# A change to a kernel

A Trainium2 kernel in Tile. Each change is traced through the code before it is run; then its result is given, and at the end why.

## The inputs

The reference program's inputs, by name, type and shape:

~~~text
L0_attn_x: float32 [4, 512, 128]
L0_attn_Wq: float32 [128, 128]
L0_attn_Wk: float32 [128, 128]
L0_attn_Wv: float32 [128, 128]
L0_attn_Wp: float32 [128, 128]
L0_attn_bp: float32 [128]
L0_attn_conv_w: float32 [128, 3]
L0_attn_conv_b: float32 [128]
L0_ffn_Wqkv: float32 [6, 128, 3072]
L0_ffn_q_scale: float32 [6, 64]
L0_ffn_k_scale: float32 [6, 64]
L0_ffn_Wo: float32 [6, 1024, 128]
L0_ffn_ln_g: float32 [6, 128]
L0_ffn_ln_b: float32 [6, 128]
L0_ffn_W1: float32 [6, 128, 682]
L0_ffn_b1: float32 [6, 682]
L0_ffn_W2: float32 [6, 341, 128]
L0_ffn_b2: float32 [6, 128]
L1_attn_Wq: float32 [128, 128]
L1_attn_Wk: float32 [128, 128]
L1_attn_Wv: float32 [128, 128]
L1_attn_Wo: float32 [128, 128]
L1_attn_alibi_slopes: float32 [16]
L1_attn_power: float32 [1]
L1_ffn_w_gate: int32 [384, 128]
L1_ffn_w_up: int32 [384, 128]
L1_ffn_w_down: int32 [128, 384]
~~~

## The kernel

This version passes the check below. Parts that the changes do not touch are left out, as marked.

~~~python
from contextlib import ExitStack
from itertools import cycle
import concourse.bass as bass
import concourse.tile as tile
from concourse import mybir
from concourse.masks import make_identity
from concourse._compat import with_exitstack
F32 = mybir.dt.float32
I32 = mybir.dt.int32
BF16 = mybir.dt.bfloat16
AF = mybir.ActivationFunctionType
ALU = mybir.AluOpType
AX = mybir.AxisListType
PSUM = bass.MemoryType.PSUM
P = 128
NB, S, D = 4, 512, 128
DEPTH = 6
H0, DH0 = 16, 64
INNER = H0 * DH0
DIN = int(D * 4 * 2 / 3)
HCH = ((0, 128), (128, 128), (256, DIN - 256))
WIN = 32
KW = 2 * WIN
H1, DH1 = 16, 8
VA = DH1 + 1
HID = 384
@with_exitstack
def sandwich(ctx: ExitStack, tc: tile.TileContext, a: dict, out: bass.AP):
    nc = tc.nc
    const = ctx.enter_context(tc.tile_pool(name="const", bufs=1))
    stream = ctx.enter_context(tc.tile_pool(name="stream", bufs=1))
    ident = const.tile([P, P], F32, name="ident")
    make_identity(nc, ident)
    mean_w = const.tile([P, P], F32, name="mean_w")
    nc.vector.memset(mean_w, 1.0 / D)
    eps = const.tile([P, 1], F32, name="eps")
    nc.vector.memset(eps, 1e-5)
    def load(pool, name, src, dtype=F32, **kw):
        t = pool.tile(list(src.shape), dtype, name=name, **kw)
        nc.sync.dma_start(out=t, in_=src)
        return t
    cent = load(const, "cent", a["cent"])
    x = [stream.tile([P, S], F32, name=f"x{b}") for b in range(NB)]
    for b in range(NB):
        nc.sync.dma_start(out=x[b], in_=a["x"][:, b * S : (b + 1) * S])
    SETS = {
# ... lines 47 to 49 left out
    NOSYNC = mybir.DependencyInfo(mybir.DependencyClass.NoSync, mybir.DependencyReason.DATA)
    phase = {"set": None, "load": None, "used": [], "kept": False}
    def table_act(out, in_, func, **kw):
        if SETS[func] != phase["set"]:
            load_set = nc.scalar.preload_act_table_set(SETS[func])
            for name in () if phase["kept"] else phase["used"]:
                tc.add_manual_dep(load_set.ins, name, NOSYNC, reason="table phase")
            phase.update(set=SETS[func], load=load_set.ins.name, used=[])
        done = nc.scalar.activation(out, in_, func, **kw)
        if not phase["kept"]:
            tc.add_manual_dep(done.ins, phase["load"], NOSYNC, reason="table phase")
        phase["used"].append(done.ins.name)
    def layernorm(work, mm, src, tag="ln_xc"):
        pm = mm.tile([P, S], F32, tag="mm", name="ln_pm")
        nc.tensor.matmul(pm, lhsT=mean_w, rhs=src, start=True, stop=True)
        xc = work.tile([P, S], F32, tag=tag, name="ln_xc")
        nc.vector.tensor_tensor(xc, src, pm, ALU.subtract)
        sd = work.tile([P, S], F32, tag="ln_sd", name="ln_sd")
        nc.scalar.activation(sd, xc, AF.Square)
        pv = mm.tile([P, S], F32, tag="mm", name="ln_pv")
        nc.tensor.matmul(pv, lhsT=mean_w, rhs=sd, start=True, stop=True)
        table_act(sd, pv, AF.Ln, bias=eps)
        table_act(sd, sd, AF.Exp, scale=-0.5)
        return xc, sd
    def add_normed(work, mm, xb, y, tag="ln_xc"):
        xc, r = layernorm(work, mm, y, tag)
        nc.vector.tensor_tensor(xc, xc, r, ALU.mult)
        nc.gpsimd.tensor_tensor(xb, xb, xc, ALU.add)
    stack = ctx.enter_context(ExitStack())
    cp = stack.enter_context(tc.tile_pool(name="f0c", bufs=1))
    wp = stack.enter_context(tc.tile_pool(name="f0w", bufs=2))
    ws = {}
    def loaded(i, n, src, **kw):
        ws[i][n] = load(wp, f"{n}_{i}", src, tag=n, **kw)
    def load_qkv(i, hf, n):
        if n == 0:
            ws.setdefault(i, {})["qkv", hf] = wp.tile(
                [P, 3 * S], F32, tag=f"wqkv{hf}", name=f"wqkv{hf}_{i}"
            )
        at = slice(n * S, (n + 1) * S)
        nc.sync.dma_start(out=ws[i]["qkv", hf][:, at], in_=a["f0_wqkv"][i, hf][:, at])
    def rotary(i, n):
        tab = ws[i][f"tab{n}"]
        nc.gpsimd.tensor_tensor(
            tab, tab, ws[i]["qks"][:, n].unsqueeze(1).unsqueeze(1).to_broadcast([P, 4, 2, DH0]),
            ALU.mult,
        )
    halves = (
        (slice(0, 64), slice(WIN, WIN + S)), (slice(64, P), slice(WIN + 1, WIN + S + 1))
    )
    cur = slice(WIN, WIN + S)
    z = [cp.tile([P, WIN + S + 1], F32, name=f"z{b}") for b in range(NB)]
    with tc.tile_pool(name="a0w", bufs=1) as awp, tc.tile_pool(name="a0", bufs=4) as work, \
            tc.tile_pool(name="a0mm", bufs=8, space=PSUM) as mm:
        wq = load(awp, "wq", a["a0_wq"])
        wkv = load(awp, "wkv", a["a0_wkv"])
        par = load(awp, "par", a["a0_par"])
        headmask = load(awp, "headmask", a["headmask"])
        wo = load(awp, "wo", a["a0_wp"])
        bp, cw, cb = par[:, 0:1], par[:, 1:4], par[:, 4:5]
        mask_f = load(awp, "mask_f", a["mask"])
        for hf in range(2):
            for n in range(3):
                load_qkv(0, hf, n)
        loaded(0, "qks", a["f0_qks"][0], bufs=1)
        for n in range(2):
            loaded(0, f"tab{n}", a["rot"][:, n])
            rotary(0, n)
        loaded(0, "wo", a["f0_wo"][0])
        for n in ("par", "w1", "w2"):
            loaded(0, n, a[f"f0_{n}"][0])
        mask = cp.tile([P, 2, 4 * KW], BF16, name="mask")
        nc.gpsimd.tensor_copy(mask, mask_f)
        identb = cp.tile([P, P], BF16, name="identb")
        nc.gpsimd.tensor_copy(identb, ident)
        mean_c = cp.tile([P, 1], F32, name="mean_c")
        nc.gpsimd.memset(mean_c, 1.0 / D)
        mhalf = cp.tile([P, 4], F32, name="mhalf")
        nc.gpsimd.memset(mhalf, -0.5)
        three = cp.tile([P, 1], F32, name="three")
        nc.gpsimd.memset(three, 3.0)
        for b in range(NB):
            nc.gpsimd.memset(z[b][:, 0 : WIN + 1], 0.0)
        def bank():
            return mm.tile([P, S], F32, tag="mm", name="pm")
        def tile_of(n, tag=None):
            return work.tile([P, S], F32, tag=tag or n, name=n)
        def spread(pc):
            sd = tile_of("sd")
            nc.scalar.activation(sd, pc, AF.Square)
            yield
            pv = bank()
            nc.tensor.matmul(pv, lhsT=mean_w, rhs=sd, start=True, stop=True)
            table_act(sd, pv, AF.Ln, bias=eps)
            table_act(sd, sd, AF.Exp, scale=-0.5)
            yield
            return sd
        def linear(b):
            for _ in range(2 * b):
                yield
            pc = bank()
            nc.tensor.matmul(pc, lhsT=cent, rhs=x[b], start=True, stop=True)
            r = yield from spread(pc)
            xn = tile_of("xn")
            nc.vector.tensor_tensor(xn, pc, r, ALU.mult)
# ... lines 155 to 157 left out
            for h in range(2):
                pk = bank().rearrange("p (t d) -> p t d", d=2 * D)
                for t in range(2):
# ... lines 161 to 163 left out
                    )
                pkv.append(pk)
            yield
            qT, kt = tile_of("qT"), work.tile([P, 4, D], F32, name="kt")
            eq, ek = tile_of("eq"), work.tile([P, 4, D], F32, name="ek")
            nc.vector.tensor_scalar_min(eq, pq, 0.0)
            table_act(eq, eq, AF.Exp)
            vt = work.tile([P, 4, D + 1], F32, name="vt")
# ... lines 172 to 193 left out
            kv = work.tile([P, D], F32, name="kv")
            nc.vector.tensor_tensor(kv, headmask, pst[:, 0:D], ALU.mult)
            ks = work.tile([P, D], F32, name="ks")
# ... lines 197 to 204 left out
            table_act(den, den, AF.Ln)
            table_act(den, den, AF.Exp, scale=-1.0)
            nc.vector.scalar_tensor_tensor(
                loc[:, 1:S], xn[:, 0 : S - 1], cw[:, 0:1], loc[:, 1:S], ALU.mult, ALU.add
# ... lines 209 to 217 left out
            nc.tensor.matmul(po, lhsT=wo, rhs=loc, start=True, stop=True)
            y = tile_of("y", "qT")
            nc.scalar.activation(y, po, AF.Identity, bias=bp)
            yield
            pc = bank()
            nc.tensor.matmul(pc, lhsT=cent, rhs=y, start=True, stop=True)
            r = yield from spread(pc)
            nc.vector.tensor_tensor(y, pc, r, ALU.mult)
            nc.vector.tensor_tensor(x[b], x[b], y, ALU.add)
            yield
            pc = bank()
            nc.tensor.matmul(pc, lhsT=cent, rhs=x[b], start=True, stop=True)
            r = yield from spread(pc)
            for rows, cols in halves:
                nc.vector.tensor_tensor(z[b][rows, cols], pc[rows, :], r[rows, :], ALU.mult)
        phase["kept"] = True
        with tc.manual_schedule():
            going = [linear(b) for b in range(NB)]
            while going:
                going = [g for g in going if next(g, going) is not going]
        phase["kept"] = False
    with tc.tile_pool(name="f0", bufs=2) as work, \
            tc.tile_pool(name="f0mm", bufs=4, space=PSUM) as mm, \
            tc.tile_pool(name="f0sc", bufs=1, space=PSUM) as scp, \
            tc.tile_pool(name="f0py", bufs=1, space=PSUM) as pyp, \
            tc.tile_pool(name="f0av", bufs=1, space=PSUM) as avp:
        steps = [(i, b, hf) for i in range(DEPTH) for b in range(NB) for hf in range(2)]
        LAST = 4 * len(steps)
        proj = {}
        def project(k, j):
            i, b, hf = steps[k]
            n, t = divmod(j, 4)
            if j == 0:
                proj[k] = {
                    "ss": work.tile([P, 2, 4, 8], F32, name="ss"), "r": {}, "sq": {}, "t12": {}
                }
            pp = mm.tile([P, S], F32, tag="mm", name="pp")
            nc.tensor.matmul(
                pp, lhsT=z[b][:, WIN + t * P : WIN + (t + 1) * P],
                rhs=ws[i]["qkv", hf][:, n * S : (n + 1) * S], start=True, stop=True,
            )
            proj[k]["pp"] = pp
        def rotate(k, j):
            i = steps[k][0]
            o, (n, t) = proj[k], divmod(j, 4)
            t12 = o["t12"][j] = work.tile([P, 2, 8, DH0], F32, name="t12")
            nc.vector.tensor_tensor(
                t12,
                o["pp"].rearrange("p (h d) -> p h d", d=DH0).unsqueeze(1)
                .to_broadcast([P, 2, 8, DH0]),
                ws[i][f"tab{n}"][:, t].unsqueeze(2).to_broadcast([P, 2, 8, DH0]),
                ALU.mult,
            )
            sq = o["sq"][j] = work.tile([P, S], F32, tag="ln_sd", name="sq")
            nc.scalar.activation(sq, o["pp"], AF.Square)
        def rotated(k, j):
            o, (n, t) = proj[k], divmod(j, 4)
            r = o["r"][j] = work.tile([P, 8, 2, 32], F32, tag="r", bufs=10, name="r")
            t12 = o["t12"].pop(j)
            t1 = t12[:, 0].rearrange("p h (s d) -> p h s d", d=32)
            t2 = t12[:, 1].rearrange("p h (s d) -> p h s d", d=32)
            nc.gpsimd.tensor_tensor(r, t1, t2[:, :, ::-1, :], ALU.add)
        def squared(k, j):
            o, (n, t) = proj[k], divmod(j, 4)
            nc.vector.tensor_reduce(
                o["ss"][:, n, t, :], o["sq"].pop(j).rearrange("p (h d) -> p h d", d=DH0), AX.X,
                ALU.add,
            )
        def norms(k):
            o = proj[k]
            rn = o["rn"] = work.tile([P, 2, 4, 8], F32, name="rn")
            table_act(rn, o["ss"], AF.Ln)
            table_act(rn, rn, AF.Exp, scale=-0.5)
        def refined(k):
            o, flat = proj[k], "p n t h -> p (n t h)"
            y, ss = o["rn"].rearrange(flat), o["ss"].rearrange(flat)
            tn = work.tile([P, 2 * 4 * 8], F32, name="tn")
            nc.gpsimd.tensor_tensor(tn, y, y, ALU.mult)
            nc.gpsimd.tensor_tensor(tn, tn, ss, ALU.mult)
            nc.gpsimd.tensor_tensor(tn, tn, three.to_broadcast([P, 2 * 4 * 8]), ALU.subtract)
            nc.gpsimd.tensor_tensor(tn, tn, mhalf[:, 0:1].to_broadcast([P, 2 * 4 * 8]), ALU.mult)
            nc.gpsimd.tensor_tensor(y, y, tn, ALU.mult)
        def normed(k, t):
            o = proj[k]
            v = o["r"][4 + t].rearrange("p h s d -> p h (s d)")
            nc.gpsimd.tensor_tensor(
                v, v, o["rn"][:, 1, t].unsqueeze(2).to_broadcast([P, 8, DH0]), ALU.mult
            )
        def turn_qk(k, j):
            o, (n, t) = proj[k], divmod(j, 4)
            if j == 0:
                o["qT"] = work.tile([P, 4, S], F32, name="qT")
            if j == 4:
                o["kT"] = work.tile([P, 4, WIN + S], F32, name="kT")
                nc.gpsimd.memset(o["kT"][:, :, 0:WIN], 0.0)
            flat = o["r"].pop(j).rearrange("p h s d -> p (h s d)")
            tp = mm.tile([P, 4, P], F32, tag="mm", name="tp")
            for p in range(4):
                nc.tensor.transpose(tp[:, p, :], flat[:, p * P : (p + 1) * P], ident)
            at = t * P + (WIN if n else 0)
            nc.scalar.copy(o["kT" if n else "qT"][:, :, at : at + P], tp)
        def value(k, t, copy):
            i, b, hf = steps[k]
            o = proj[k]
            if t == 0:
                o["vn"] = work.tile([P, 4, S], F32, name="vn")
            pv = mm.tile([P, S], F32, tag="mm", name="pv")
            nc.tensor.matmul(
                pv, lhsT=z[b][:, WIN + t * P : WIN + (t + 1) * P],
                rhs=ws[i]["qkv", hf][:, 2 * S :], start=True, stop=True,
            )
            copy(o["vn"][:, t, :], pv)
            if t == 3:
                vn = o["vn"]
                ve = work.tile([P, 4, S], F32, name="ve")
                nc.sync.dma_start(out=ve[0:96], in_=vn[0:96])
                nc.sync.dma_start(out=ve[96:P, 1:4], in_=vn[96:P, 0:3])
                nc.sync.dma_start(out=ve[96:P, 0], in_=vn[96:P, 3])
                o["vs"] = (ve, vn)
        def score(k, p):
            o = proj[k]
            sc = scp.tile([P, 2, S], F32, tag="sc", name="sc")
            scores = o["sc"] = sc[:, :, 0 : 4 * KW].rearrange("p e (j k) -> p e j k", k=KW)
            for w in range(4):
                for e in range(2):
                    rows = slice(64 * e, 64 * e + 64)
                    nc.tensor.matmul(
                        sc[32 * w : 32 * w + 32, e, 0 : 4 * KW],
                        lhsT=identb[rows, 64 * e : 64 * e + 32], rhs=mask[rows, int(w == 0)],
                        start=True, stop=False, skip_group_check=True,
                    )
            for j in range(4):
                for w in range(4):
                    q0 = j * P + w * WIN
                    for e in range(2):
                        rows = slice(64 * e, 64 * e + 64)
                        nc.tensor.matmul(
                            scores[32 * w : 32 * w + 32, e, j, :],
                            lhsT=o["qT"][rows, p, q0 : q0 + WIN],
                            rhs=o["kT"][rows, p, q0 : q0 + KW],
                            start=False, stop=True, skip_group_check=True,
                        )
            raw = sc[:, 0, 4 * KW : 4 * KW + 8].rearrange("p (e j) -> p e j", e=2)
            nc.vector.tensor_reduce(raw, scores, AX.X, ALU.max, negate=True)
            top = o["top"] = work.tile([P, 2, 4], F32, name="top")
            o["rq"] = o["rn"][:, 0, :, 2 * p : 2 * p + 2]
            nc.vector.tensor_tensor(top, raw, o["rq"].rearrange("p j e -> p e j"), ALU.mult)
            o["pr"] = work.tile([P, 2, 4, KW], F32, name="pr")
            o["den"] = work.tile([P, 2, 4], F32, name="den")
        def exponentials(k, e):
            o = proj[k]
            for j in range(4):
                table_act(
                    o["pr"][:, e, j, :], o["sc"][:, e, j, :], AF.Exp,
                    bias=o["top"][:, e, j : j + 1], scale=o["rq"][:, j, e : e + 1],
                    accum_out=o["den"][:, e, j : j + 1],
                )
        def normalise(k):
            o = proj[k]
            nc.vector.reciprocal(o["den"], o["den"])
            nc.gpsimd.tensor_tensor(
                o["pr"], o["pr"], o["den"].unsqueeze(3).to_broadcast([P, 2, 4, KW]), ALU.mult
            )
            return o["pr"]
        turns = []
        for n in range(3):
            t = cp.tile([P, 2, 2, 8, 32], F32, name=f"pT{n}")
            nc.vector.memset(t, 0.0)
            turns.append(t)
        turns = cycle(turns)
        def by_key(pr):
            blocks = work.tile([P, 2, 8, 32], F32, name="blocks")
            nc.vector.transpose(
                blocks.rearrange("p b n q -> p n b q"),
                pr.rearrange("p e j (b q) -> p (e j) b q", q=32),
            )
            pT = next(turns)
            for c in range(2):
                for half in range(2):
                    r = 64 * c + 32 * half
                    for b in range(2):
                        row = (r + 32 * b - 32) % P
                        nc.sync.dma_start(out=pT[row : row + 32, c, half], in_=blocks[r : r + 32, b])
            return pT
        def weighted(k, p, pT):
            vs = proj[k]["vs"]
            av = avp.tile([P, S], F32, name="av")
            for j in range(4):
                for c in range(2):
                    q0 = j * P + c * 64
                    for e in range(2):
                        nc.tensor.matmul(
                            av[64 * e : 64 * e + 64, q0 : q0 + 64],
                            lhsT=vs[c][:, j, (2 * p + e) * DH0 : (2 * p + e + 1) * DH0],
                            rhs=pT[:, c, :, 4 * e + j, :], start=True, stop=True,
                        )
            return av
        def output(i, c, t, py):
            nc.tensor.matmul(py, lhsT=ws[i]["wo"][:, c, :], rhs=t, start=(c == 0), stop=(c == 7))
        ff = {}
        LATE = (3, 4, 5, 6, 7, 7, 8, 9, 10, 11, 12, 13, 14)
        def ff_part(i, b, part):
            w, zb = ws[i], z[b]
            if part == 1:
                for rows, cols in halves:
                    nc.vector.tensor_tensor(
                        zb[rows, cols], zb[rows, cols], ff["py"][rows, :], ALU.add
                    )
            elif part == 2:
                pt = mm.tile([P, 4, P], F32, tag="mm", name="pt")
                for t in range(4):
                    nc.tensor.transpose(
                        pt[:, t, :], zb[:, WIN + t * P : WIN + (t + 1) * P], ident
                    )
                ff["xt"] = work.tile([P, 4, P], F32, tag="xt", bufs=1, name="xt")
                nc.scalar.copy(ff["xt"], pt)
            elif part == 3:
                st = work.tile([P, 4, 6], F32, tag="st", bufs=1, name="st")
                ff["mv"] = mv = work.tile([P, 4, 2], F32, tag="mv", bufs=1, name="mv")
                for t in range(4):
                    nc.vector.bn_stats(out=st[:, t, :], in_=ff["xt"][:, t, :])
                for t in range(4):
                    nc.vector.bn_aggr(out=mv[:, t, :], in_=st[:, t, :])
                rs = ff["rs"] = work.tile([P, 4], F32, name="rs")
                nc.vector.tensor_scalar_add(rs, mv[:, :, 1], 1e-5)
                nc.gpsimd.tensor_tensor(rs, rs, mhalf, ALU.pow)
            elif part == 4:
                xt, mean = ff["xt"], ff["mv"][:, :, 0:1]
                nc.gpsimd.tensor_tensor(xt, xt, mean.to_broadcast([P, 4, P]), ALU.subtract)
                rs = ff["rs"].unsqueeze(2)
                nc.gpsimd.tensor_tensor(xt, xt, rs.to_broadcast([P, 4, P]), ALU.mult)
            elif part == 5:
                px = mm.tile([P, 4, P], F32, tag="mm", name="px")
                for t in range(4):
                    nc.tensor.transpose(px[:, t, :], ff["xt"][:, t, :], ident)
                ff["xg"] = work.tile([P, S], F32, tag="xg", bufs=1, name="xg")
                nc.scalar.activation(
                    ff["xg"], px.rearrange("p t c -> p (t c)"), AF.Identity,
                    bias=w["par"][:, 5:6], scale=w["par"][:, 4:5],
                )
            elif part == 6:
                ff["gl"] = []
                for c, (h0, m) in enumerate(HCH):
                    pg = mm.tile([P, S], F32, tag="mm", name="pg")
                    nc.tensor.matmul(
                        pg[:m], lhsT=w["w1"][:, DIN + h0 : DIN + h0 + m], rhs=ff["xg"],
                        start=True, stop=True,
                    )
                    gl = work.tile([P, S], F32, tag="gl", bufs=3, name="gl")
                    table_act(gl[:m], pg[:m], AF.Gelu, bias=w["par"][:m, 10 + c : 11 + c])
                    ff["gl"].append(gl)
            elif part in (7, 8):
                for c in ((0,), (1, 2))[part - 7]:
                    h0, m = HCH[c]
                    pa = mm.tile([P, S], F32, tag="mm", name="pa")
                    nc.tensor.matmul(
                        pa[:m], lhsT=w["w1"][:, h0 : h0 + m], rhs=ff["xg"], start=True, stop=True
                    )
                    gl = ff["gl"][c]
                    nc.vector.scalar_tensor_tensor(
                        gl[:m], pa[:m], w["par"][:m, 7 + c : 8 + c], gl[:m], ALU.add, ALU.mult
                    )
            else:
                py = mm.tile([P, S], F32, tag="mm", name="py")
                for c, (_, m) in enumerate(HCH):
                    nc.tensor.matmul(
                        py, lhsT=w["w2"][:m, c, :], rhs=ff["gl"][c][:m, :],
                        start=(c == 0), stop=(c == 2),
                    )
# ... lines 487 to 492 left out
        def residual(b, part):
            if not res:
                t = wp.tile([P, 3 * S], F32, tag="wqkv0", name="res")
                res.update(y=t[:, 0:S], sd=t[:, S : 2 * S])
            y, sd = res["y"], res["sd"]
            if part == 1:
                for rows, cols in halves:
                    nc.gpsimd.tensor_copy(y[rows, :], z[b][rows, cols])
            elif part == 2:
                pc = mm.tile([P, S], F32, tag="mm", name="pc")
                nc.tensor.matmul(pc, lhsT=cent, rhs=y, start=True, stop=True)
                nc.scalar.activation(sd, pc, AF.Square)
                nc.vector.tensor_copy(y, pc)
            elif part == 3:
                pv = mm.tile([P, S], F32, tag="mm", name="pv")
                nc.tensor.matmul(pv, lhsT=mean_w, rhs=sd, start=True, stop=True)
                table_act(sd, pv, AF.Ln, bias=eps)
                table_act(sd, sd, AF.Exp, scale=-0.5)
            elif part == 4:
                nc.vector.tensor_tensor(y, y, sd, ALU.mult)
                nc.gpsimd.tensor_tensor(x[b], x[b], y, ALU.add)
        def inside(s, ahead):
            k, q = divmod(s + ahead, 4)
            return (k, q) if 0 <= k < len(steps) else None
        def parts(s, some):
            for part in some:
                g, left = divmod(s - LATE[part - 1], 8)
                if left or not 1 <= g <= DEPTH * NB:
                    continue
                if part < 10:
                    ff_part(*divmod(g - 1, NB), part)
                elif g > NB * (DEPTH - 1):
                    residual((g - 1) % NB, part - 9)
        fresh, by_keys = {}, {}
        def weights(i, at):
            if i > 0 and at == 9:
                loaded(i, "par", a["f0_par"][i])
                loaded(i, "w1", a["f0_w1"][i])
            elif i > 0 and at == 10:
                loaded(i, "w2", a["f0_w2"][i])
            if i + 1 == DEPTH:
                return
            i += 1
            if at in (5, 6, 7):
                load_qkv(i, 0, at - 5)
            elif at in (11, 13, 14):
                load_qkv(i, 1, (11, 13, 14).index(at))
            elif at == 15:
                loaded(i, "wo", a["f0_wo"][i])
            elif at == 17:
                loaded(i, "qks", a["f0_qks"][i], bufs=1)
                loaded(i, "tab0", a["rot"][:, 0])
            elif at == 18:
                loaded(i, "tab1", a["rot"][:, 1])
            elif at in (19, 20):
                rotary(i, at - 19)
        phase["kept"] = True
        with tc.manual_schedule():
            for s in range(-8, LAST + LATE[-1] + 1):
                here, rot, before, turn, val = (inside(s, n) for n in (0, 8, 7, 4, 2))
                fold = turn if turn and turn[1] == 0 else None
                scale = turn if turn and turn[1] < 2 else None
                copy = nc.scalar.copy
                if s % 8 == LATE[5] % 8 and LATE[5] < s:
                    copy = nc.vector.tensor_copy
                if here:
                    score(*here)
                parts(s, (2, 5, 7, 8, 9))
                if rot:
                    project(rot[0], 2 * rot[1])
                if here:
                    exponentials(here[0], 0)
                if fold:
                    squared(before[0], 2 * before[1] + 1)
                    ss = proj[fold[0]]["ss"]
                    nc.vector.tensor_scalar_max(ss, ss, 1e-24)
                if rot:
                    rotate(rot[0], 2 * rot[1])
                if before and not fold:
                    squared(before[0], 2 * before[1] + 1)
                if turn:
                    turn_qk(turn[0], 2 * turn[1])
                if fold:
                    norms(fold[0])
                back = inside(s, -4)
                if back:
                    i, b, hf = steps[back[0]]
                    c = 4 * hf + back[1]
                    if c == 0:
                        ff["py"] = pyp.tile([P, S], F32, name="py")
                    output(i, c, attn, ff["py"])
                if s - 1 in fresh:
                    by_keys[s - 1] = by_key(fresh.pop(s - 1))
                parts(s, (1, 3))
                if rot:
                    squared(rot[0], 2 * rot[1])
                    rotated(rot[0], 2 * rot[1])
                if fold:
                    refined(fold[0])
                parts(s, (4,))
                if rot:
                    project(rot[0], 2 * rot[1] + 1)
                if here:
                    exponentials(here[0], 1)
                if turn:
                    turn_qk(turn[0], 2 * turn[1] + 1)
                back = inside(s, -3)
                if back:
                    av = weighted(*back, by_keys.pop(s - 3))
                if rot:
                    rotate(rot[0], 2 * rot[1] + 1)
                if back:
                    attn = work.tile([P, S], F32, tag="attn", name="attn")
                    copy(attn, av)
                if val:
                    value(*val, copy)
                if rot:
                    rotated(rot[0], 2 * rot[1] + 1)
                if here:
                    fresh[s] = normalise(here[0])
                if scale:
                    normed(scale[0], 2 * scale[1])
                    normed(scale[0], 2 * scale[1] + 1)
                parts(s, (6, 10, 11, 12, 13))
                if here:
                    weights(*divmod(s, 32))
        phase["kept"] = False
    stack.close()
    with tc.tile_pool(name="f1w", bufs=1) as gp, tc.tile_pool(name="a1w", bufs=1) as wp, \
            tc.tile_pool(name="a1", bufs=2) as work, \
            tc.tile_pool(name="a1s", bufs=3, space=PSUM) as sp, \
            tc.tile_pool(name="a1o", bufs=2, space=PSUM) as op:
        wqk = load(wp, "wqk", a["a1_wqk"])
        wv = load(wp, "wv", a["a1_wv"])
        far = load(work, "far", a["far"], tag="la", bufs=3)
        par = load(wp, "par", a["a1_par"])
        tri = load(work, "tri", a["tri"], tag="la", bufs=3)
        selden = load(wp, "selden", a["selden"])
        wo = load(wp, "wo", a["a1_wo"])
        ws = []
        for n in ("wg", "wu", "wd"):
            raw = load(work, f"{n}_int", a[f"f1_{n}"], I32, tag="raw", bufs=1)
            t = gp.tile([P, HID], F32, name=n)
            nc.gpsimd.tensor_scalar(t, raw, 1.0 / 127.0, None, ALU.mult)
            ws.append(t)
        wg, wu, wd = ws
        power = par[:, 8:9]
        scale = 1.0 / DH1**0.5 * 16.0
        two = wp.tile([P, 1], F32, name="two")
        nc.vector.memset(two, 2.0)
        one = wp.tile([P, 1], F32, name="one")
        nc.vector.memset(one, 1.0)
        tiny = wp.tile([P, 1], F32, name="tiny")
        nc.vector.memset(tiny, 1e-6)
        vas = []
        for n in range(2):
            va = wp.tile([P, 4, H1, 32], F32, name=f"va{n}")
# ... lines 650 to 652 left out
        mp = wp.tile([P, 1], F32, name="mp")
        nc.vector.memset(mp, 10000.0)
        table_act(mp, mp, AF.Ln, bias=two, scale=2.0)
        nc.vector.tensor_scalar(mp, mp, -1.0, None, ALU.mult)
        table_act(mp, mp, AF.Exp, scale=power)
        masked = wp.tile([P, S], F32, name="masked")
        nc.vector.tensor_scalar(masked, tri, mp, None, ALU.mult)
        ext = []
        for n in range(2):
            e = wp.tile([P, 4, S], F32, name=f"ext{n}")
# ... lines 663 to 667 left out
        def bank(name):
            return sp.tile([P, 2, S], F32, tag="sc", name=name)[:, 0]
        def centred(src, xc, sd):
            pc = bank("pc")
            nc.tensor.matmul(pc, lhsT=cent, rhs=src, start=True, stop=True)
            nc.vector.tensor_copy(xc, pc)
            nc.scalar.activation(sd, xc, AF.Square)
        def spread(sd):
            pv = bank("pvar")
            nc.tensor.matmul(pv, lhsT=mean_w, rhs=sd, start=True, stop=True)
            table_act(sd, pv, AF.Ln, bias=eps)
            table_act(sd, sd, AF.Exp, scale=-0.5)
        def scaled(xc, sd):
            nc.vector.tensor_tensor(xc, xc, sd, ALU.mult)
        PARTS = (
# ... lines 683 to 689 left out
        def projected(o, n, g2):
            if g2 == 0:
                o["qk", n] = work.tile([P, 4, S], F32, tag=f"qk{n}", name="qk")
            t = o["qk", n]
            pq = sp.tile([P, 2, S], F32, tag="sc", name="pq")
# ... lines 695 to 705 left out
        def value(o, va):
            pv = bank("pv")
            for k in range(4):
                nc.tensor.matmul(
                    pv[:, k * P : (k + 1) * P], lhsT=o["xn"][:, k * P : (k + 1) * P], rhs=wv,
                    start=True, stop=True,
                )
            for k in range(4):
                nc.vector.tensor_copy(
                    va[:, k, :, 0:DH1],
                    pv[:, k * P : (k + 1) * P].rearrange("p (h d) -> p h d", d=DH1),
                )
            o["va"] = va
        def scores(o, q, i):
            la = work.tile([P, 4, S], F32, tag="la", bufs=3, name="la")
            lb = work.tile([P, 4, S], F32, tag="lb", bufs=6, name="lb")
            pss = [sp.tile([P, 2, S], F32, tag="sc", name="ps") for _ in range(2)]
# ... lines 723 to 738 left out
        def logs(la, lb):
            table_act(la, la, AF.Ln, bias=two, scale=2.0)
            table_act(lb, lb, AF.Ln, bias=one, scale=2.0)
            nc.gpsimd.tensor_tensor(lb, lb, la, ALU.subtract)
        def powers(lb, i):
            table_act(lb, lb, AF.Exp, scale=power)
            for _, _, _, at in PARTS[i]:
                d = lb[:, :, at : at + P]
                nc.gpsimd.affine_select(
                    out=d, in_=d, pattern=[[0, 4], [1, P]], compare_op=ALU.is_ge,
                    fill=0.0, base=0, channel_multiplier=-1,
                )
        def values(o, q, i, lb):
            for g, k, _, at in PARTS[i]:
                if ("po", 2 * q + g) not in o:
                    po = o["po", 2 * q + g] = op.tile([P, S], F32, tag="po", name="po")
# ... lines 755 to 770 left out
        def divided(o, g, piece):
            if piece == 0:
                o["os", g] = work.tile([P, S], F32, tag="os", name="os")
                nc.vector.tensor_copy(o["os", g], o.pop(("po", g)))
            elif piece == 1:
                pd = bank("pd")
                nc.tensor.matmul(pd, lhsT=selden, rhs=o["os", g], start=True, stop=True)
                rd = o["rd", g] = work.tile([P, S], F32, tag="rd", name="rd")
                table_act(rd, pd, AF.Ln, bias=tiny)
                table_act(rd, rd, AF.Exp, scale=-1.0)
            else:
                on = o["on", g] = work.tile([P, S], F32, tag="on", bufs=5, name="on")
                nc.gpsimd.tensor_tensor(on, o.pop(("os", g)), o.pop(("rd", g)), ALU.mult)
        def extras(b, r):
            o = batches[b]
            if r == -10:
                o["xn"] = work.tile([P, S], F32, name="xn")
                o["sd"] = work.tile([P, S], F32, tag="sd", bufs=3, name="sd")
# ... lines 789 to 801 left out
            if r == 17:
# ... lines 803 to 807 left out
                o["y"] = work.tile([P, S], F32, name="y")
                nc.vector.tensor_copy(o["y"], py)
            elif r == 18:
                o["sd"] = work.tile([P, S], F32, tag="sd", bufs=3, name="sd")
# ... lines 812 to 817 left out
            elif r == 21:
                o["xg"] = gp.tile([P, S], F32, name=f"xg{b}")
                o["sd"] = work.tile([P, S], F32, tag="sd", bufs=3, name="sd")
# ... lines 821 to 828 left out
        with tc.manual_schedule():
# ... lines 830 to 842 left out
            def summed(b, hs, y):
                py = op.tile([P, S], F32, tag="po", name="py")
                for c in range(3):
                    nc.tensor.matmul(
                        py, lhsT=wd[:, c * P : (c + 1) * P], rhs=hs[:, c],
                        start=(c == 0), stop=(c == 2),
                    )
                nc.vector.tensor_copy(y, py)
            def inner(b):
                o = batches[b]
                o["hs"] = hs = work.tile([P, 4, S], F32, tag="lb", bufs=6, name="hs")
                for c in range(3):
                    pgu = sp.tile([P, 2, S], F32, tag="sc", name="pgu")
                    for n, wt in enumerate((wg, wu)):
                        nc.tensor.matmul(
                            pgu[:, n], lhsT=wt[:, c * P : (c + 1) * P], rhs=o["xg"],
                            start=True, stop=True,
                        )
                    table_act(hs[:, c], pgu[:, 0], AF.Silu)
                    nc.vector.tensor_tensor(hs[:, c], hs[:, c], pgu[:, 1], ALU.mult)
            def squares(b):
                o = batches[b]
                pc = sp.tile([P, 2, S], F32, tag="sc", name="pc")
                nc.tensor.matmul(pc[:, 0], lhsT=cent, rhs=o["xg"], start=True, stop=True)
                o["sd"] = work.tile([P, S], F32, tag="on", bufs=5, name="sd")
                nc.scalar.activation(o["sd"], pc[:, 0], AF.Square)
                nc.vector.tensor_copy(o["xg"], pc[:, 0])
            def added(b):
                o = batches[b]
                pv = sp.tile([P, 2, S], F32, tag="sc", name="pvar")
                nc.tensor.matmul(pv[:, 0], lhsT=mean_w, rhs=o["sd"], start=True, stop=True)
                table_act(o["sd"], pv[:, 0], AF.Ln, bias=eps)
                table_act(o["sd"], o["sd"], AF.Exp, scale=-0.5)
                nc.vector.tensor_tensor(o["xg"], o["xg"], o["sd"], ALU.mult)
                nc.vector.tensor_tensor(x[b], x[b], o["xg"], ALU.add)
                nc.sync.dma_start(out=out[:, b * S : (b + 1) * S], in_=x[b])
# ... lines 879 to 888 left out
def constants():
    import numpy as np
    f = np.float32
    half = np.arange(0, DH0, 2, dtype=f)
# ... lines 893 to 896 left out
    scale = base[None, :] ** ((t - f(S // 2)) / f(WIN // 2))[:, None]
    inv = f(1.0) / scale
    cos, sin = np.cos(freqs), np.sin(freqs)
    rot = np.stack(
        [
            np.stack([np.concatenate([cos, cos], 1) * np.tile(m, 2),
                      np.concatenate([sin, -sin], 1) * np.tile(m, 2)], 1)
# ... lines 904 to 907 left out
    rot = rot.reshape(4, P, 2, 2, DH0).transpose(1, 2, 0, 3, 4)
    p = np.arange(P)
    key = np.arange(KW) - WIN
    back = (p % 64)[:, None] - key[None, :]
# ... lines 912 to 946 left out
    par = np.zeros((DEPTH, P, 13), f)
    par[:, :, 4], par[:, :, 5], par[:, :, 6] = i["L0_ffn_ln_g"], i["L0_ffn_ln_b"], i["L0_ffn_b2"]
    w2 = np.zeros((DEPTH, P, 3, D), f)
# ... lines 950 to 963 left out
    par = np.ones((4, 32, 9), f)
# ... lines 965 to 973 left out
def kernel(**inputs):
# ... lines 975 to 981 left out
    for name, v in host.items():
        v = np.ascontiguousarray(v)
        arrays[f"in_{name}"] = v
        args[name] = nc.dram_tensor(
            f"in_{name}", v.shape, mybir.dt.from_np(v.dtype), kind="ExternalInput"
        ).ap()
    out = nc.dram_tensor("out_0", (D, NB * S), F32, kind="ExternalOutput").ap()
# ... lines 989 to 994 left out
~~~

## The check

Each version is built for the chip and then run in the instruction-level simulator with its race detector on. The run must end, and the outputs must be finite and agree with the reference within bounds. A version can fail by a data race, a semaphore race, a deadlock, NaN or inf, wrong values, a read of memory that it has not written, or a refusal by the build. The simulator fills memory that was never written with NaN and refuses most reads of bytes that still belong to an earlier tile. Tile gives a tile its slot at its first write; tiles of one tag take their slots in the order in which the code first writes them, while other ready work may be reordered; a deadlock over slots is found when the kernel is built.

## Change 1, to the kernel above

~~~diff
--- before.py
+++ after.py
@@ -1,5 +1,4 @@
 from contextlib import ExitStack
-from itertools import cycle
 import concourse.bass as bass
 import concourse.tile as tile
 from concourse import mybir
@@ -128,6 +127,8 @@
         nc.gpsimd.memset(mhalf, -0.5)
         three = cp.tile([P, 1], F32, name="three")
         nc.gpsimd.memset(three, 3.0)
+        minus = cp.tile([P, 1], F32, name="minus")
+        nc.gpsimd.memset(minus, -1.0)
         for b in range(NB):
             nc.gpsimd.memset(z[b][:, 0 : WIN + 1], 0.0)
         def bank():
@@ -272,7 +273,9 @@
             nc.scalar.activation(sq, o["pp"], AF.Square)
         def rotated(k, j):
             o, (n, t) = proj[k], divmod(j, 4)
-            r = o["r"][j] = work.tile([P, 8, 2, 32], F32, tag="r", bufs=10, name="r")
+            r = o["r"][j] = work.tile(
+                [P, 8, 2, 32], F32, tag=("rq", "rk")[n], bufs=(5, 6)[n], name="r"
+            )
             t12 = o["t12"].pop(j)
             t1 = t12[:, 0].rearrange("p h (s d) -> p h s d", d=32)
             t2 = t12[:, 1].rearrange("p h (s d) -> p h s d", d=32)
@@ -285,7 +288,7 @@
             )
         def norms(k):
             o = proj[k]
-            rn = o["rn"] = work.tile([P, 2, 4, 8], F32, name="rn")
+            rn = o["rn"] = work.tile([P, 2, 4, 8], F32, bufs=3, name="rn")
             table_act(rn, o["ss"], AF.Ln)
             table_act(rn, rn, AF.Exp, scale=-0.5)
         def refined(k):
@@ -303,19 +306,34 @@
             nc.gpsimd.tensor_tensor(
                 v, v, o["rn"][:, 1, t].unsqueeze(2).to_broadcast([P, 8, DH0]), ALU.mult
             )
-        def turn_qk(k, j):
-            o, (n, t) = proj[k], divmod(j, 4)
-            if j == 0:
-                o["qT"] = work.tile([P, 4, S], F32, name="qT")
-            if j == 4:
+        def turn_k(k, t):
+            o = proj[k]
+            if t == 0:
                 o["kT"] = work.tile([P, 4, WIN + S], F32, name="kT")
                 nc.gpsimd.memset(o["kT"][:, :, 0:WIN], 0.0)
-            flat = o["r"].pop(j).rearrange("p h s d -> p (h s d)")
+            flat = o["r"].pop(4 + t).rearrange("p h s d -> p (h s d)")
             tp = mm.tile([P, 4, P], F32, tag="mm", name="tp")
             for p in range(4):
                 nc.tensor.transpose(tp[:, p, :], flat[:, p * P : (p + 1) * P], ident)
-            at = t * P + (WIN if n else 0)
-            nc.scalar.copy(o["kT" if n else "qT"][:, :, at : at + P], tp)
+            nc.scalar.copy(o["kT"][:, :, WIN + t * P : WIN + (t + 1) * P], tp)
+        def flip_q(k, t):
+            o = proj[k]
+            if t == 0:
+                o["qb"] = work.tile([P, 4, 4, 4, 32], F32, name="qb")
+            nc.vector.transpose(
+                o["qb"][:, :, :, t, :].rearrange("p f a q -> p a f q"),
+                o["r"].pop(t).rearrange("p h s d -> p (h s) d").rearrange(
+                    "p (a f) d -> p a f d", f=4
+                ),
+            )
+        def place_q(k, n):
+            o = proj[k]
+            if n == 0:
+                o["qT"] = work.tile([P, 4, 4, 4, 32], F32, name="qT")
+            for f in range(4):
+                nc.sync.dma_start(
+                    out=o["qT"][32 * f : 32 * f + 32, n], in_=o["qb"][32 * n : 32 * n + 32, f]
+                )
         def value(k, t, copy):
             i, b, hf = steps[k]
             o = proj[k]
@@ -330,9 +348,9 @@
             if t == 3:
                 vn = o["vn"]
                 ve = work.tile([P, 4, S], F32, name="ve")
-                nc.sync.dma_start(out=ve[0:96], in_=vn[0:96])
-                nc.sync.dma_start(out=ve[96:P, 1:4], in_=vn[96:P, 0:3])
-                nc.sync.dma_start(out=ve[96:P, 0], in_=vn[96:P, 3])
+                nc.sync.dma_start(out=ve[32:P], in_=vn[0:96])
+                nc.sync.dma_start(out=ve[0:32, 1:4], in_=vn[96:P, 0:3])
+                nc.sync.dma_start(out=ve[0:32, 0], in_=vn[96:P, 3])
                 o["vs"] = (ve, vn)
         def score(k, p):
             o = proj[k]
@@ -353,7 +371,7 @@
                         rows = slice(64 * e, 64 * e + 64)
                         nc.tensor.matmul(
                             scores[32 * w : 32 * w + 32, e, j, :],
-                            lhsT=o["qT"][rows, p, q0 : q0 + WIN],
+                            lhsT=o["qT"][rows, w, p, j, :],
                             rhs=o["kT"][rows, p, q0 : q0 + KW],
                             start=False, stop=True, skip_group_check=True,
                         )
@@ -379,39 +397,34 @@
                 o["pr"], o["pr"], o["den"].unsqueeze(3).to_broadcast([P, 2, 4, KW]), ALU.mult
             )
             return o["pr"]
-        turns = []
-        for n in range(3):
-            t = cp.tile([P, 2, 2, 8, 32], F32, name=f"pT{n}")
-            nc.vector.memset(t, 0.0)
-            turns.append(t)
-        turns = cycle(turns)
         def by_key(pr):
             blocks = work.tile([P, 2, 8, 32], F32, name="blocks")
             nc.vector.transpose(
                 blocks.rearrange("p b n q -> p n b q"),
                 pr.rearrange("p e j (b q) -> p (e j) b q", q=32),
             )
-            pT = next(turns)
-            for c in range(2):
-                for half in range(2):
-                    r = 64 * c + 32 * half
-                    for b in range(2):
-                        row = (r + 32 * b - 32) % P
-                        nc.sync.dma_start(out=pT[row : row + 32, c, half], in_=blocks[r : r + 32, b])
-            return pT
-        def weighted(k, p, pT):
-            vs = proj[k]["vs"]
-            av = avp.tile([P, S], F32, name="av")
+            pT = work.tile([P, 2, 8, 32], F32, bufs=3, name="pT")
+            for h in (0, 64):
+                even, odd = slice(h, h + 32), slice(h + 32, h + 64)
+                nc.sync.dma_start(out=pT[odd, 0], in_=blocks[even, 1])
+                nc.sync.dma_start(out=pT[even, 1], in_=blocks[odd, 0])
+            return pT, blocks
+        def in_place(pT, blocks):
+            for h in (0, 64):
+                even, odd = slice(h, h + 32), slice(h + 32, h + 64)
+                nc.gpsimd.tensor_copy(pT[even, 0], blocks[even, 0])
+                nc.gpsimd.tensor_copy(pT[odd, 1], blocks[odd, 1])
+        def weighted(k, p, pT, h, av):
+            vs, rows = proj[k]["vs"], slice(64 * h, 64 * h + 64)
             for j in range(4):
                 for c in range(2):
-                    q0 = j * P + c * 64
+                    q0 = 256 * h + 64 * j + 32 * c
                     for e in range(2):
                         nc.tensor.matmul(
-                            av[64 * e : 64 * e + 64, q0 : q0 + 64],
-                            lhsT=vs[c][:, j, (2 * p + e) * DH0 : (2 * p + e + 1) * DH0],
-                            rhs=pT[:, c, :, 4 * e + j, :], start=True, stop=True,
+                            av[64 * e : 64 * e + 64, q0 : q0 + 32],
+                            lhsT=vs[c][rows, j, (2 * p + e) * DH0 : (2 * p + e + 1) * DH0],
+                            rhs=pT[rows, c, 4 * e + j, :], start=True, stop=True,
                         )
-            return av
         def output(i, c, t, py):
             nc.tensor.matmul(py, lhsT=ws[i]["wo"][:, c, :], rhs=t, start=(c == 0), stop=(c == 7))
         ff = {}
@@ -441,11 +454,15 @@
                 rs = ff["rs"] = work.tile([P, 4], F32, name="rs")
                 nc.vector.tensor_scalar_add(rs, mv[:, :, 1], 1e-5)
                 nc.gpsimd.tensor_tensor(rs, rs, mhalf, ALU.pow)
+                off = ff["off"] = work.tile([P, 4], F32, tag="off", bufs=1, name="off")
+                nc.gpsimd.tensor_tensor(off, mv[:, :, 0], rs, ALU.mult)
+                nc.gpsimd.tensor_tensor(off, off, minus.to_broadcast([P, 4]), ALU.mult)
             elif part == 4:
-                xt, mean = ff["xt"], ff["mv"][:, :, 0:1]
-                nc.gpsimd.tensor_tensor(xt, xt, mean.to_broadcast([P, 4, P]), ALU.subtract)
-                rs = ff["rs"].unsqueeze(2)
-                nc.gpsimd.tensor_tensor(xt, xt, rs.to_broadcast([P, 4, P]), ALU.mult)
+                for t in range(4):
+                    nc.scalar.activation(
+                        ff["xt"][:, t, :], ff["xt"][:, t, :], AF.Identity,
+                        bias=ff["off"][:, t : t + 1], scale=ff["rs"][:, t : t + 1],
+                    )
             elif part == 5:
                 px = mm.tile([P, 4, P], F32, tag="mm", name="px")
                 for t in range(4):
@@ -548,13 +565,15 @@
                 rotary(i, at - 19)
         phase["kept"] = True
         with tc.manual_schedule():
-            for s in range(-8, LAST + LATE[-1] + 1):
-                here, rot, before, turn, val = (inside(s, n) for n in (0, 8, 7, 4, 2))
-                fold = turn if turn and turn[1] == 0 else None
-                scale = turn if turn and turn[1] < 2 else None
+            for s in range(-10, LAST + LATE[-1] + 1):
+                here, rot, before, flip = (inside(s, n) for n in (0, 10, 9, 9))
+                fold, turn, val = (inside(s, n) for n in (6, 5, 2))
+                first = fold and fold[1] == 0
                 copy = nc.scalar.copy
                 if s % 8 == LATE[5] % 8 and LATE[5] < s:
                     copy = nc.vector.tensor_copy
+                if turn:
+                    place_q(*turn)
                 if here:
                     score(*here)
                 parts(s, (2, 5, 7, 8, 9))
@@ -562,17 +581,17 @@
                     project(rot[0], 2 * rot[1])
                 if here:
                     exponentials(here[0], 0)
-                if fold:
+                if first:
                     squared(before[0], 2 * before[1] + 1)
                     ss = proj[fold[0]]["ss"]
                     nc.vector.tensor_scalar_max(ss, ss, 1e-24)
                 if rot:
                     rotate(rot[0], 2 * rot[1])
-                if before and not fold:
+                if before and not first:
                     squared(before[0], 2 * before[1] + 1)
                 if turn:
-                    turn_qk(turn[0], 2 * turn[1])
-                if fold:
+                    turn_k(*turn)
+                if first:
                     norms(fold[0])
                 back = inside(s, -4)
                 if back:
@@ -587,32 +606,39 @@
                 if rot:
                     squared(rot[0], 2 * rot[1])
                     rotated(rot[0], 2 * rot[1])
-                if fold:
+                if first:
                     refined(fold[0])
+                if s - 1 in by_keys:
+                    in_place(*by_keys[s - 1])
                 parts(s, (4,))
                 if rot:
                     project(rot[0], 2 * rot[1] + 1)
                 if here:
                     exponentials(here[0], 1)
-                if turn:
-                    turn_qk(turn[0], 2 * turn[1] + 1)
                 back = inside(s, -3)
                 if back:
-                    av = weighted(*back, by_keys.pop(s - 3))
+                    pT, _ = by_keys.pop(s - 3)
+                    av = avp.tile([P, S], F32, name="av")
+                    weighted(*back, pT, 0, av)
                 if rot:
                     rotate(rot[0], 2 * rot[1] + 1)
-                if back:
-                    attn = work.tile([P, S], F32, tag="attn", name="attn")
-                    copy(attn, av)
                 if val:
                     value(*val, copy)
+                if back:
+                    weighted(*back, pT, 1, av)
+                    attn = work.tile([P, S], F32, tag="attn", name="attn")
+                    copy(
+                        attn.rearrange("p (j h c) -> p j h c", j=4, h=2),
+                        av.rearrange("p (h j c) -> p j h c", j=4, h=2),
+                    )
+                if flip:
+                    flip_q(*flip)
                 if rot:
                     rotated(rot[0], 2 * rot[1] + 1)
                 if here:
                     fresh[s] = normalise(here[0])
-                if scale:
-                    normed(scale[0], 2 * scale[1])
-                    normed(scale[0], 2 * scale[1] + 1)
+                if fold:
+                    normed(*fold)
                 parts(s, (6, 10, 11, 12, 13))
                 if here:
                     weights(*divmod(s, 32))
~~~

### Trace

1. The diff, hunk by hunk.
- `cycle` import removed.
- `minus` [P,1] is added in `cp` and memset to -1.
- `rotated`: tag `r` (10 slots) splits into `rq` (5) and `rk` (6).
- `rn` gets 3 slots.
- `turn_qk` splits into `turn_k` (PE), `flip_q` (DVE transpose into `qb`) and `place_q` (SP DMAs into `qT`).
- `ve` now holds the previous window at each row block.
- `score` reads `qT[rows, w, p, j, :]`.
- The zeroed `pT0..2` in `cp` go; `work` gets `pT` [P,2,8,32] with 3 slots, plus `in_place`.
- `weighted` runs in halves h with K=64.
- LayerNorm part 3 adds `off`; part 4 moves to ScalarE.
- The step loop starts at -10, with offsets 10, 9, 9, 6, 5, 2.

2. Is `qb` laid out as `place_q` expects? The transpose gives `qb[32w+d, f, a, t, q]` = r_t[32w+q, 128a+32f+d]. `place_q(k, n)` moves it to `qT[32f+d, n, a, t, q]`. Score reads window w, pair p, tile j. The indices agree, and both transpose operands have the 4-D form of `by_key`.

3. Are all bytes written in time? For step k, r0 and r1 come at s=4k-10, r2 and r3 at 4k-9. Flips t=0..3 run at 4k-9..4k-6, placements at 4k-5..4k-2, the first score at 4k. For k=0 that is -10, -9..-6, -5..-2, 0. For k=47 the placements end at 186 and score starts at 188. Every `qT` window is filled first.

4. Slots of `rq` and `rk`. r3 leaves at 4k-6, where the next r0 arrives, so `rq` needs few of its five. K pieces are scaled at 4k-6+t and turned at 4k-5+t. At 4k-3, piece 7 of k and four new ones are live, five of six. `rn(k)` lives from 4k-6 to 4k+3; `rn(k+3)` comes at 4k+6, so `bufs=3` holds.

5. Does `squared` finish before `norms`? At s=4k-6, `before` is (k,3), so j=7 is reduced just before the max and `norms(k)`. The line `if first: squared(before[0], 2 * before[1] + 1)` closes this.

6. Values and probabilities. `ve[32:P]` takes `vn[0:96]`, and `ve[0:32]` takes rows 96..127 of the tile before. For even query window 2h, c=0 pairs `ve` even rows (window 2h-1) with block b=0, and odd rows (window 2h) with b=1. `pT[even,0]=blocks[even,0]` and `pT[odd,0]=blocks[even,1]` match. For 2h+1, `vn` pairs with `blocks[odd,0]` and `blocks[odd,1]`. All four quarters of `pT` are written for each h. Output column 256h+64j+32c is reordered by `p (h j c) -> p j h c` to 128j+64h+32c. The values are right.

7. Slot order of `qT`: `place_q(k+2, 0)` at s=4k+3 stands before `score(k, 3)`, the last reader of `qT(k)`, with two slots. Is that a cycle? The SP DMA waits for PE; that score needs no later SP work, so separate queues make progress. Likewise at 4k+6 the copy of `value(k+2, 0)` waits for `weighted(k, 3, pT, 1, av)`, while PE needs nothing behind that copy. A builder that fixed one global order could object, but no printed line shows one.

8. Row tiles: h=0 uses SBUF rows 0-63 and h=1 rows 64-127, both into the one `av` bank. The Trainium skill's PSUM page says TensorE writes from different row tiles into one bank and quadrant collide. The K=128 matmul of `value` usually stands between. `val` ends at s=189 while `back` runs to 194, so at 190..194 the halves are adjacent. This is a possible bank conflict, late in the run.

9. `pT` and `blocks`: `pT(m)` is written at m+1 and read at m+3; the fourth tile comes at m+4, so three slots suffice. `in_place` runs on GpSimd over SBUF only, at starts 0, 32, 64, 96. Part 4 uses ScalarE `Identity` with [P,1] bias and scale from `off` and `rs`, both written in part 3. Mean times rs, negated, is the right bias.

10. Is `z` ready for the earlier projection? Part 9 of layer i, batch b is at 32i+8b+18; the next projection is at 32i+8b+22. `rotary` ends at 32i+20 and the first use is at 32i+22. Both hold.

11. Space, since `qb` adds 2 × 8192 bytes. Bytes per partition, each tile rounded to 32:
- `const`: 3×512+32 = 1568; `x`: 8192. Together 9760.
- `cp`: z 4×2208 = 8832, mask 1024, identb 256, four small tiles 128. Sum 10240.
- `wp`: wqkv0 and wqkv1 24576, qks 512, tabs 8192, wo 8192, par 128, w1 5504, w2 3072. Sum 50176.

12. `work`: ss 512, t12 8192, ln_sd 4096, rq 10240, rk 12288, rn 768, tn 512, kT 17408, qb 16384, qT 16384, vn 16384, ve 16384, top and den 128, pr 4096, blocks 4096, pT 6144, xt 2048, st, mv, rs and off 224, xg 2048, gl 6144, attn 4096. Running: 8704, 12800, 23040, 35328, 36096, 36608, 54016, 70400, 86784, 103168, 119552, 119680, 123776, 127872, 134016, 136064, 136288, 138336, 144480, 148576.

13. Total: 9760+10240+50176+148576 = 218752. The Trainium skill's SBUF page gives 224 KiB less 16 KiB of DMA scratch, 208 KiB = 212992. The sum is 5760 bytes over. Does the same sum admit the passing code? It lacks `qb` 16384, the new `pT` 6144, one r slot 2048, one rn slot 256, and `off` and `minus` 64, and has 12288 for the old `pT` tiles: 206144, which fits. Left-out lines of `ff_part` could only add. The a0 pools close before these open, and `cp` and `wp` stay open until `stack.close()`, so no pool in the sum can be dropped.

14. Weighing: dataflow, layouts and lifetimes hold. The adjacent halves at s=190..194 are a possible conflict at run time. The space excess is met at the build, on every schedule, and comes first. The forecast is a refusal for lack of SBUF; the doubt is the exact usable limit, as the excess is under 6 KiB.

Verdict before the run: the build refuses it (chance of passing: 24 in 100).

### Result

The version was refused by the build.

~~~text
ValueError: Not enough space for pool "f0" with 145.09375 kb per partition, max_allocated=0 in MemoryType.SB. There was 139.3125 kb per partition left
  Pool allocated at kernel.py:240
  line 1016, in kernel: sandwich(tc, args, out)
~~~

## Trying a fix

Steps 11 to 13 hold: the message's 145.09375 kb is step 12's 148576 bytes for `f0`. The 139.3125 kb left is 142656, so 5920 are missing, 160 more than step 13 said. Recounted, `rq` needs three slots and `rk` five; that returns 6144.

~~~diff
--- before.py
+++ after.py
@@ -275,5 +275,5 @@
             o, (n, t) = proj[k], divmod(j, 4)
             r = o["r"][j] = work.tile(
-                [P, 8, 2, 32], F32, tag=("rq", "rk")[n], bufs=(5, 6)[n], name="r"
+                [P, 8, 2, 32], F32, tag=("rq", "rk")[n], bufs=(3, 5)[n], name="r"
             )
             t12 = o["t12"].pop(j)
~~~

The pool falls to 142432 bytes, 224 under the space left. In `rq`, `flip_q(k, 0)` stands before the write of r3, so three are live at most; in `rk`, `turn_k(k, 2)` stands before pieces 6 and 7 of k+1, so five. The risk is what the refusal hid: `qT` and `vn` of k+2 are written ahead of the last reader of k, and the two row tiles of `av` lie adjacent at the end. Chance of passing: 57 in 100.

The patched version failed with a data race.

~~~text
PsumBankConflict: PSUM bank conflict (core 0): PE WRITE(av_1177) and the earlier PE WRITE(av_1177) both use PSUM bank 7, partitions 0-31, and nothing orders them: the earlier instruction is PE instruction #348 and engine PE is only synchronized with PE instructions through #279. PSUM collision: two Tensor Engine matmuls from different row tiles (stationary operands at SBUF partitions 0 and 64, tiling mode 64x64) write the same PSUM bank quadrant (partitions 0-63 and 0-63) without ordering. The PE array runs different row tiles of one tiling mode concurrently; on trn2 this is NRT error 1004 (PSUM_COLLISION) at 4 or more fp32 columns per matmul and silently wrong sums at 1-2 columns. Order the two with a semaphore wait, or put them on different banks. (neuron-cc's scheduler fences such pairs, in a pass concourse does not run; Tile serializes the accesses to each PSUM bank.)
[cut]
~~~

### A second try, on top of the first

The space fault is gone: the kernel builds, and a second fault that the refusal hid shows. Both writes named are to one `av`, in bank 7, from stationary operands at SBUF partitions 0 and 64: `weighted(*back, pT, 0, av)` and `weighted(*back, pT, 1, av)`, which step 8 named. The change set it off with `lhsT=vs[c][rows, ...]`. No reader stands between the halves, so queue order alone joins them; a matmul of `value` between them is no wait. The rest of the message is cut. The repair can supply a wait or another bank. The pools fill all eight banks: 4, 2, 1 and 1. A second `av` in the same slot supplies the wait, once the first half is copied out before it. In `score`, the row tiles `e` already have a bank each.

~~~diff
--- before.py
+++ after.py
@@ -623,13 +623,14 @@
                 if rot:
                     rotate(rot[0], 2 * rot[1] + 1)
+                if back:
+                    attn = work.tile([P, S], F32, tag="attn", name="attn")
+                    joined = attn.rearrange("p (j h c) -> p j h c", j=4, h=2)
+                    copy(joined[:, :, 0], av[:, 0:256].rearrange("p (j c) -> p j c", j=4))
                 if val:
                     value(*val, copy)
                 if back:
+                    av = avp.tile([P, S], F32, name="av")
                     weighted(*back, pT, 1, av)
-                    attn = work.tile([P, S], F32, tag="attn", name="attn")
-                    copy(
-                        attn.rearrange("p (j h c) -> p j h c", j=4, h=2),
-                        av.rearrange("p (h j c) -> p j h c", j=4, h=2),
-                    )
+                    copy(joined[:, :, 1], av[:, 256:S].rearrange("p (j c) -> p j c", j=4))
                 if flip:
                     flip_q(*flip)
~~~

With one slot in `avp`, the second half's first matmul waits for the first copy, which waited for the first half's matmuls; the next step's `av` waits likewise. Each copy reads only the 256 columns its tile had written, and both land at 128j+64h. The first copy stands before the copy of `value`, so the wait for a `vn` slot closes no cycle. SBUF and PSUM totals stay. A further fault behind the race is the remaining doubt. Chance of passing: 80 in 100.

The patched version passed the check.

The run confirms that the build accepts the space and that the second half of `weighted` is now ordered behind the first; the patched version was not run on a chip. The wait is real order, so the patch cures both faults. It gives up the single copy into `attn` and, at s=190..194, the overlap of the two halves on TensorE. The slot counts 3 and 5 and the split copy passed together; neither was tested alone in a passing version.

## Why change 1 failed

Pool `f0` must fit in what the open SBUF pools leave. In `f0` the change adds `qb` (16384), a three-slot `pT` (6144), an eleventh `r` slot (2048), a third `rn` slot (256) and `off` (32), 24864 bytes. `minus` adds 32 and the old `pT` tiles free 12288, so the growth is 12608. The earlier kernel had 6688 spare, which had kept it within the limit.

The second fault has its own rule. The Trainium skill's PSUM page says that different row tiles may not write one bank and quadrant at the same time, and Tile gives two TensorE writes to a bank of one tile queue order only. Before the change each matmul of `weighted` read all 128 rows, so `av` had no second row tile. The patched version puts a ScalarE or VectorE copy between the halves, and the slot of `av` carries the wait.

On a chip. The build refuses this version, so no program exists and nothing reaches a chip.

The trace in hindsight. The forecast was right. Steps 11 to 13 decided it, and step 12's total equals the message to the byte.

Step 11's parts sum to 70176, and with the message's 142656 left they imply a limit of 212832, 160 under step 13's 212992. No printed tile accounts for the 160 bytes. Step 13 is therefore false in "5760 bytes over" (5920). The first try's "Steps 11 to 13 hold" is right for the cause and for the totals, not for the limit and this excess.

Step 10 leans on `ff_part`'s left-out end. Step 8's second fault is real: the first try met it once the space was found. The message does not say at which `s` it fell, so it does not confirm "late in the run", and a `value` matmul in between is not the wait that it asks for. Both orders that step 7 doubted, `place_q` ahead of `score` and the `value` copy ahead of the second `weighted` half, stand in the patched version, which passed.

To carry over. When a change adds tiles or slots while the space is nearly full, add up every open SBUF pool in bytes, slots times padded size, and compare the growth with the spare room rather than only with the tiles removed. When it splits a matmul by rows and the row tiles, of one tiling mode, would write one PSUM bank and quadrant, give each its own bank or put a wait or an explicit drain between them.
